# A change to a kernel

A Trainium2 kernel in Tile for eight cores. Each change is traced through the code before it is run; then its result is given, and at the end why.

## The inputs

From the reference program:

~~~python
kernel_name = 'mk_rec_standalone_d1_rec_r8_745814'
_drawn_inputs = setup_float32
def setup_float32(seed: int=0):
    np.random.seed(seed)
    _w = jnp.asarray
    def _rec_inputs():
        import jax
        import jax.numpy as jnp
        _rk = jax.random.key(0)
        r_x0 = -0.000292821 + 1.00034 * jax.random.normal(jax.random.fold_in(_rk, 1), (512, 32, 64), jnp.float32)
        return r_x0
    r_x0 = _rec_inputs()
    def _L0_rec_setup():
        import jax, jax.numpy as jnp
        import numpy as np
        B, M, D = (256, 32, 64)
        SIZES = (128, 128, 128)
        def _cin(x0, Ws, bs):
            h = x0
            outs = []
            n = len(Ws)
            for i in range(n):
                H = h.shape[1]
                Wk = Ws[i].reshape(Ws[i].shape[0], H, M)
                xk = jax.nn.relu(jnp.einsum('bhd,bmd,ohm->bod', h, x0, Wk) + bs[i][None, :, None])
                if i != n - 1:
                    half = xk.shape[1] // 2
                    outs.append(xk[:, :half])
                    h = xk[:, half:]
                else:
                    outs.append(xk)
            return jnp.concatenate([o.sum(axis=-1) for o in outs], axis=1)
        key = jax.random.key(0)
        ks = jax.random.split(key, 7)
        x0 = jax.random.normal(ks[0], (B, M, D), dtype=jnp.float32)
        inp = {'x0': x0}
        prev = M
        for i, s in enumerate(SIZES):
            inp[f'W{i + 1}'] = jax.random.normal(ks[1 + 2 * i], (s, prev * M), dtype=jnp.float32) * 0.05
            inp[f'b{i + 1}'] = jnp.zeros((s,), dtype=jnp.float32)
            prev = s // 2 if i != len(SIZES) - 1 else s
        return inp
    _L0_rec_all = _L0_rec_setup()
    _L0_rec_in = {k: v for k, v in _L0_rec_all.items() if k in ('W1', 'b1', 'W2', 'b2', 'W3', 'b3')}
    del _L0_rec_all
    return {'r_x0': r_x0, 'L0_rec_W1': _L0_rec_in['W1'], 'L0_rec_b1': _L0_rec_in['b1'], 'L0_rec_W2': _L0_rec_in['W2'], 'L0_rec_b2': _L0_rec_in['b2'], 'L0_rec_W3': _L0_rec_in['W3'], 'L0_rec_b3': _L0_rec_in['b3']}
def setup_float32(seed=0):
    import zlib
    import numpy as np
    out = dict(_drawn_inputs(seed))
    spreads = {'L0_rec_b1': (0.0, 0.34), 'L0_rec_b2': (0.0, 0.398), 'L0_rec_b3': (0.0, 0.358)}
    factors = {}
    for name, (base, spread) in spreads.items():
        noise = np.random.default_rng([zlib.crc32(name.encode()), seed]).standard_normal(out[name].shape)
        drawn = base * np.exp(spread * noise) if base else spread * noise
        out[name] = jnp.asarray(drawn.astype(out[name].dtype))
    for name, factor in factors.items():
        out[name] = (out[name] * factor).astype(out[name].dtype)
    return out
def setup_inputs():
    return {k: jnp.asarray(v).astype(jnp.bfloat16) for k, v in setup_float32(0).items()}
~~~

## The kernel

This version passes the check below.

~~~python
import concourse.bass as bass
from concourse import mybir
from concourse.masks import make_identity
BF = mybir.dt.bfloat16
F32 = mybir.dt.float32
ALU = mybir.AluOpType
ACT = mybir.ActivationFunctionType
AX = mybir.AxisListType
NCH = 8
CW = 512
def input_shard_spec():
    return {"r_x0": (("core_a", "core_b", "hbm"), None, None)}
def view(t, off, dims):
    base = t[:]
    return bass.AP(base.tensor, base.offset + off, [list(base.ap[0])] + [list(d) for d in dims])
def kernel(tc, ins, outs):
    nc = tc.nc
    with (
        tc.sbuf_pool(name="const", bufs=1) as cp,
        tc.sbuf_pool(name="bp", bufs=4) as bp,
        tc.sbuf_pool(name="b1p", bufs=3) as b1p,
        tc.sbuf_pool(name="zp", bufs=9) as zp,
        tc.sbuf_pool(name="zgp", bufs=10) as zgp,
        tc.sbuf_pool(name="ap", bufs=3) as ap_,
        tc.psum_pool(name="psb", bufs=8) as psb,
        tc.tile_pool(name="dram", bufs=1, space=bass.MemoryType.DRAM) as dp,
        tc.manual_schedule(),
        nc.allow_low_precision(reason="bf16 operands; sums are fp32 inside, stored at output precision"),
    ):
        body(tc, nc, ins, outs, cp, bp, b1p, zp, zgp, ap_, psb, dp)
def body(tc, nc, ins, outs, cp, bp, b1p, zp, zgp, ap_, psb, dp):
    x, out = ins["r_x0"], outs[0]
    W1, W2, W3 = ins["L0_rec_W1"], ins["L0_rec_W2"], ins["L0_rec_W3"]
    xt = x[:, :, :].rearrange("b m d -> m b d")
    xm = dp.tile([48, 4096], BF, name="xm")
    b10 = cp.tile([128, 4, CW], BF, name="b10")
    xr01 = cp.tile([32, 2, CW], BF, name="xr01")
    xr0 = cp.tile([128, 2, CW], BF, name="xr0")
    xr1 = cp.tile([128, 2, CW], BF, name="xr1")
    zr01 = cp.tile([128, 2, CW], BF, name="zr01")
    zr = cp.tile([128, 2, CW], BF, name="zr")
    w1 = cp.tile([128, 32, 32], BF, name="w1")
    w2 = cp.tile([128, 4096], BF, name="w2")
    w3 = cp.tile([128, 4096], BF, name="w3")
    braw = cp.tile([128, 3], BF, name="braw")
    bias = cp.tile([128, 3], F32, name="bias")
    ident = cp.tile([128, 128], BF, name="ident")
    id2 = cp.tile([128, 64], BF, name="id2")
    E = cp.tile([128, 8, 128], BF, name="E")
    S = cp.tile([128, 4, 128], BF, name="S")
    xs = cp.tile([128, CW], BF, name="xs")
    warm = cp.tile([128, CW], BF, name="warm")
    wx = cp.tile([128, 49, 48], BF, name="wx")
    V = cp.tile([128, 20, 32], BF, name="V")
    w1T = cp.tile([128, 5, 128], BF, name="w1T")
    wT = [cp.tile([128, 16, 128], BF, name=f"wT{i}") for i in range(2)]
    acc12 = cp.tile([128, 64], BF, name="acc12")
    acc3 = cp.tile([128, 64], BF, name="acc3")
    xmf = xm[:, :]
    def bd(v, d=64):
        return v.rearrange("m (b d) -> m b d", d=64)
    def xrows(row, dims, lo, n):
        return bass.AP(xmf.tensor, xmf.offset + row * 4096 + lo, [list(d) for d in dims] + [[1, n]])
    A2 = [None] * NCH
    A3 = [None] * NCH
    S12 = [None] * NCH
    B = [None] * NCH
    B1 = [None] * NCH
    P1 = [None] * NCH
    P2 = [None] * NCH
    Z1 = [None] * NCH
    Z2 = [None] * NCH
    Z3 = [None] * NCH
    def stage_x(lo, hi):
        b = slice(lo // 64, hi // 64)
        nc.sync.dma_start(out=bd(xm[0:32, lo:hi]), in_=xt[:, b])
        nc.sync.dma_start(out=bd(xm[32:48, lo:hi]), in_=xt[0:16, b])
    def load_l1(c, last=nc.sync):
        lo = c * CW
        b1 = b1p.tile([128, 4, CW], BF, name="b1")
        for t, (row, step) in enumerate(((0, 0), (1, 4), (1, 0), (3, 4))):
            (nc.sync if t < 3 else last).dma_start(
                out=b1[:, t], in_=xrows(row, [[step * 4096, 4], [4096, 32]], lo, CW)
            )
        if c == 1:
            nc.sync.dma_start(out=xr01[:, 1], in_=xrows(16, [[4096, 32]], lo, CW))
        B1[c] = b1
    def load_b(c, k=0, n=16):
        lo = c * CW
        if B[c] is None:
            B[c] = bp.tile([128, 16, CW], BF, name="b")
        step = min(n, 8)
        for k0 in range(k, k + n, step):
            for j in range(2):
                nc.sync.dma_start(
                    out=B[c][64 * j : 64 * j + 64, k0 : k0 + step],
                    in_=xrows(16 * j + k0, [[0, 64], [4096, step]], lo, CW),
                )
    sel = {}
    def sel_mm(c, ks):
        for k in ks:
            p = psb.tile([128, CW], F32, name="pb")
            nc.tensor.matmul(p[:], E[:, k], B1[c][:, 0], start=True, stop=True)
            sel[c, k] = p
    def sel_cp(c, ks):
        for k in ks:
            nc.scalar.copy(out=B[c][:, k], in_=sel.pop((c, k))[:])
    def sel_b(c, ks):
        for k in ks:
            sel_mm(c, (k,))
            sel_cp(c, (k,))
    def rem_mm(c, g, zz):
        P1[c] = psb.tile([128, CW], F32, name="pb")
        rs = slice(32 * g, 32 * g + 32)
        nc.tensor.matmul(P1[c][:], w1T[rs, 4], zz, start=True, stop=False, tile_position=(32 * g, 0))
    def rem01(c, eng):
        eng.tensor_tensor(
            out=zr01[0:32, c], in0=B1[c][0:32, 0], in1=xr01[:, c], op=ALU.mult
        )
    def load_xr(q, c, n):
        for xr, row in ((xr0, 0), (xr1, 16)):
            nc.sync.dma_start(out=xr[0 : 32 * n, q], in_=xrows(row, [[CW, n], [4096, 32]], c * CW, CW))
    def rem(q, n):
        nc.vector.tensor_tensor(
            out=zr[0 : 32 * n, q], in0=xr0[0 : 32 * n, q], in1=xr1[0 : 32 * n, q], op=ALU.mult
        )
    def rem_mms(q, c, n):
        for g in range(n):
            rem_mm(c + g, g, zr[32 * g : 32 * g + 32, q])
    def z1(c):
        z, b1 = zp.tile([128, 4, CW], BF, name="z"), B1[c]
        nc.vector.tensor_tensor(out=z[:, 0:3], in0=b1[:, 0:3], in1=b1[:, 1:4], op=ALU.mult)
        nc.vector.tensor_tensor(out=z[:, 3], in0=b1[:, 3], in1=b1[:, 0], op=ALU.mult)
        Z1[c] = z
    def l1(c, late=None):
        l1_mm(c, late)
        l1_act(c)
    def l1_mm(c, late=None):
        if late is not None:
            P1[c] = psb.tile([128, CW], F32, name="pb")
        p = P1[c]
        for i, t in enumerate(range(4)):
            nc.tensor.matmul(p[:], w1T[:, t], Z1[c][:, t], start=late is not None and i == 0, stop=late is None and i == 3)
        if late is not None:
            nc.tensor.matmul(p[:], w1T[:, 4], late, start=False, stop=True)
    def l1_act(c):
        p = P1[c]
        a2 = ap_.tile([128, CW], BF, name="a2")
        nc.scalar.activation(a2[0:64], p[64:128], ACT.Relu, bias=bias[64:128, 0:1])
        nc.scalar.activation(a2[64:128], p[64:128], ACT.Relu, bias=bias[64:128, 0:1])
        A2[c] = a2
    def s1(c):
        s12 = ap_.tile([128, CW], BF, name="s12")
        nc.scalar.activation(s12[0:64], P1[c][0:64], ACT.Relu, bias=bias[0:64, 0:1])
        S12[c] = s12
    def prod_v(c, a, ks):
        n, k = len(ks), ks[0]
        z = zp.tile([128, 4, CW], BF, name="z")
        nc.vector.tensor_tensor(
            out=z[:, 0:n], in0=a[:].unsqueeze(1).broadcast_to([128, n, CW]), in1=B[c][:, k : k + n], op=ALU.mult
        )
        return [(k + i, z[:, i]) for i in range(n)]
    def prod_g(c, a, k):
        zg = zgp.tile([128, CW], BF, name="zg")
        nc.gpsimd.tensor_tensor(out=zg[:], in0=a[:], in1=B[c][:, k], op=ALU.mult)
        return [(k, zg[:])]
    def prods(c, a, npool, low=False, mid={}):
        zs, zd = [], []
        kp = range(0, npool) if low else range(16 - npool, 16)
        lo, hi = (npool, 16) if low else (0, 16 - npool)
        for k in kp:
            zs += prod_g(c, a, k)
        for i, k in enumerate(range(lo, hi, 4)):
            zd += prod_v(c, a, range(k, min(k + 4, hi)))
            if i in mid:
                mid[i]()
        return zd + zs
    def macs(p, w, zz, between):
        for i, (k, z) in enumerate(zz):
            nc.tensor.matmul(p[:], wT[w][:, k], z, start=i == 0, stop=i == 15)
            if i in between:
                between[i]()
    def l2(c, between={}, s=True):
        p = psb.tile([128, CW], F32, name="pb")
        P2[c] = p
        macs(p, 0, Z2[c], between)
        a3 = ap_.tile([128, CW], BF, name="a3")
        nc.scalar.activation(a3[0:64], p[64:128], ACT.Relu, bias=bias[64:128, 1:2])
        nc.scalar.activation(a3[64:128], p[64:128], ACT.Relu, bias=bias[64:128, 1:2])
        A3[c] = a3
        if s:
            s2(c)
    def s2(c):
        nc.scalar.activation(S12[c][64:128], P2[c][0:64], ACT.Relu, bias=bias[0:64, 1:2])
    def l3(c, between={}):
        p = psb.tile([128, CW], F32, name="pb")
        macs(p, 1, Z3[c], between)
        r = ap_.tile([128, CW], BF, name="r3")
        for b in range(8):
            nc.scalar.activation(
                r[:, 64 * b : 64 * b + 64], p[:, 64 * b : 64 * b + 64], ACT.Relu,
                bias=bias[:, 2:3], accum_out=acc3[:, 8 * c + b : 8 * c + b + 1],
            )
    def red(c):
        nc.vector.tensor_reduce(
            out=acc12[:, 8 * c : 8 * c + 8], in_=S12[c][:].rearrange("p (b d) -> p b d", d=64), axis=AX.X, op=ALU.add
        )
    def wtrans(i, hf):
        w = (w2, w3)[i]
        pt = psb.tile([128, 1024], BF, name="pb")
        for kk in range(8):
            k = 8 * hf + kk
            nc.tensor.transpose(pt[:, 128 * kk : 128 * kk + 128], w[:, k : k + 32 * 127 + 1 : 32], ident[:])
        return pt
    def wcopy(i, hf, pt, eng):
        eng(out=wT[i][:, 8 * hf : 8 * hf + 8], in_=pt[:].rearrange("p (t o) -> p t o", o=128))
    nc.gpsimd.dma_start(out=w1[:], in_=W1[:, :])
    nc.sync.dma_start(out=bd(xs[0:32, :]), in_=xt[:, 0:8])
    stage_x(0, 1024)
    nc.scalar.preload_act_table(ACT.Relu)
    nc.sync.dma_start(out=w2[:, 2032:4080], in_=W2[:, :])
    nc.sync.dma_start(out=bd(xr01[0:16, 0]), in_=xt[16:32, 0:8])
    nc.sync.dma_start(out=bd(xr01[16:32, 0]), in_=xt[0:16, 0:8])
    nc.vector.memset(warm[:], 0.0)
    nc.gpsimd.memset(ident[:], 0.0)
    make_identity(nc, ident[:], nomemset=True)
    nc.vector.memset(xs[32:64, :], 0.0)
    nc.vector.memset(xs[64:128, :], 0.0)
    nc.vector.memset(S[:], 0.0)
    pw = psb.tile([128, CW], F32, name="pb")
    for _ in range(6):
        nc.tensor.matmul(pw[:], warm[:, 0:128], warm[:], start=True, stop=True)
    nc.vector.tensor_reduce(
        out=id2[:, 0:32], in_=ident[:].rearrange("p (r c) -> p c r", r=4), axis=AX.X, op=ALU.add
    )
    nc.vector.tensor_copy(out=id2[:, 32:64], in_=id2[:, 0:32])
    idb = id2[0:32, :]
    for t, (step, g) in enumerate(((1, 0), (2, 4))):
        nc.vector.tensor_copy(
            out=S[0:32, t:4:2].rearrange("p t (g i) -> p t g i", g=4),
            in_=bass.AP(idb.tensor, idb.offset + t, [list(idb.ap[0]), [step, 2], [g, 4], [1, 32]]),
        )
    nc.gpsimd.memset(E[:], 0.0)
    src = ident[0:32, :]
    src = bass.AP(src.tensor, src.offset, [list(src.ap[0]), [1, 8], [16, 2], [0, 64]])
    nc.gpsimd.tensor_copy(out=E[0:32].rearrange("p k (j h) -> p k j h", j=2), in_=src)
    nc.vector.memset(zr01[32:64], 0.0)
    nc.vector.memset(zr01[64:128], 0.0)
    nc.gpsimd.tensor_copy(out=wx[:, 0:32, 32:48], in_=w1[:, :, 0:16])
    load_l1(1, nc.gpsimd)
    nc.gpsimd.dma_start(out=braw[:, 0:1], in_=ins["L0_rec_b1"][:].unsqueeze(1))
    load_b(0, 8, 4)
    load_b(0, 12, 4)
    for i, n in enumerate(("L0_rec_b2", "L0_rec_b3")):
        nc.sync.dma_start(out=braw[:, i + 1 : i + 2], in_=ins[n][:].unsqueeze(1))
    load_b(1, 8, 8)
    stage_x(1024, 2048)
    nc.sync.dma_start(out=w3[:, 2032:4080], in_=W3[:, :])
    load_b(1, 4, 4)
    load_l1(2)
    load_xr(0, 2, 2)
    load_b(2)
    load_l1(3)
    stage_x(2048, 4096)
    load_b(3)
    nc.gpsimd.tensor_copy(out=w2[:, 0:2032], in_=w2[:, 2032:4064])
    B1[0] = b10
    for t in range(4):
        p = psb.tile([128, CW], F32, name="pb")
        nc.tensor.matmul(p[:], S[:, t], xs[:], start=True, stop=True)
        nc.scalar.copy(out=b10[:, t], in_=p[:])
    nc.vector.tensor_copy(out=wx[:, 0:32, 0:32], in_=w1[:])
    nc.vector.tensor_copy(out=wx[:, 32:48, 0:32], in_=w1[:, 0:16, :])
    nc.vector.tensor_copy(out=wx[:, 32:48, 32:33], in_=w1[:, 0:16, 0:1])
    nc.vector.tensor_copy(out=wx[:, 32, 33:48], in_=w1[:, 0, 1:16])
    for t0, step, off, s0 in ((0, 384, 0, 1), (128, 128, 49, 0)):
        nc.vector.tensor_tensor(
            out=view(V, t0, [[step, 2], [32, 4], [1, 32]]),
            in0=view(wx, off + s0, [[2, 2], [4, 4], [49, 32]]),
            in1=view(wx, off + 48 * s0, [[96, 2], [192, 4], [49, 32]]),
            op=ALU.add,
        )
    nc.vector.tensor_copy(out=V[:, 4, :], in_=view(wx, 49, [[49, 32]]))
    nc.vector.tensor_copy(out=V[:, 16:20, :], in_=view(wx, 16, [[0, 4], [49, 32]]))
    z = zp.tile([128, 4, CW], BF, name="z")
    for t in range(4):
        nc.vector.tensor_tensor(out=z[:, t], in0=b10[:, t], in1=b10[:, (t + 1) % 4], op=ALU.mult)
    rem01(0, nc.vector)
    nc.vector.tensor_copy(out=bias[:, 0:1], in_=braw[:, 0:1])
    sel_mm(0, (0, 1))
    pt = psb.tile([128, 1024], BF, name="pb")
    for t in range(5):
        nc.tensor.transpose(
            pt[:, 128 * t : 128 * t + 128], V[:, 4 * t : 4 * t + 4, :].rearrange("p s i -> p (s i)"), ident[:]
        )
    nc.scalar.copy(out=w1T[:], in_=pt[:, 0:640].rearrange("p (t o) -> p t o", o=128))
    Z1[0] = z
    sel_cp(0, (0, 1))
    sel_mm(0, (2, 3, 4, 5, 6))
    l1(0, late=zr01[:, 0])
    sel_cp(0, (2, 3, 4))
    z1(1)
    rem01(1, nc.gpsimd)
    pt0 = wtrans(0, 0)
    pt1 = wtrans(0, 1)
    sel_cp(0, (5, 6))
    l1_mm(1, late=zr01[:, 1])
    sel_b(0, (7,))
    wcopy(0, 0, pt0, nc.vector.tensor_copy)
    zP = prod_g(0, A2[0], 0) + prod_g(0, A2[0], 1)
    zA = prod_v(0, A2[0], (2, 3))
    wcopy(0, 1, pt1, nc.vector.tensor_copy)
    l1_act(1)
    zC = prod_v(0, A2[0], range(8, 12))
    nc.vector.tensor_copy(out=bias[:, 1:3], in_=braw[:, 1:3])
    zB = prod_v(0, A2[0], range(4, 8))
    zD = prod_v(0, A2[0], range(12, 14))
    zQ = prod_g(0, A2[0], 14) + prod_g(0, A2[0], 15)
    Z2[0] = zA + zP + zC + zB + zD + zQ
    l2(0, {1: lambda: sel_b(1, (0, 1)), 3: lambda: sel_b(1, (2, 3))}, s=False)
    s1(0)
    zP = sum((prod_g(1, A2[1], k) for k in range(13, 16)), [])
    zC = prod_v(1, A2[1], range(8, 12))
    zA = prod_v(1, A2[1], range(0, 4))
    nc.vector.tensor_copy(out=w3[:, 0:2032], in_=w3[:, 2032:4064])
    zD = prod_v(1, A2[1], range(12, 13))
    zQ = sum((prod_g(0, A3[0], k) for k in range(12, 16)), [])
    zB = prod_v(1, A2[1], range(4, 8))
    Z2[1] = zC + zA + zD + zP + zB
    def w3prep():
        pt0 = wtrans(1, 0)
        wcopy(1, 0, pt0, nc.scalar.copy)
        pt1 = wtrans(1, 1)
        wcopy(1, 1, pt1, nc.vector.tensor_copy)
    z3A = prod_v(0, A3[0], range(0, 4))
    l2(1, {7: w3prep}, s=False)
    s2(0)
    s1(1)
    s2(1)
    z1(2)
    rem(0, 2)
    z3B = prod_v(0, A3[0], range(4, 8))
    z3C = prod_v(0, A3[0], range(8, 12))
    Z3[0] = z3A + z3B + z3C + zQ
    l3(0, {3: lambda: (rem_mms(0, 2, 2), l1(2))})
    s1(2)
    Z3[1] = prods(1, A3[1], 4)
    Z2[2] = prods(2, A2[2], 4, mid={0: lambda: z1(3)})
    l3(1, {11: lambda: l1(3)})
    l2(2)
    s1(3)
    red(0)
    red(1)
    load_l1(4)
    load_xr(1, 4, 4)
    load_b(4)
    Z2[3] = prods(3, A2[3], 4, low=True)
    z1(4)
    load_l1(5)
    l2(3)
    load_b(5)
    Z3[2] = prods(2, A3[2], 4, mid={0: lambda: rem(1, 4)})
    l3(2, {7: lambda: (rem_mms(1, 4, 4), l1(4))})
    s1(4)
    red(2)
    Z3[3] = prods(3, A3[3], 4)
    z1(5)
    l3(3, {11: lambda: l1(5)})
    s1(5)
    red(3)
    Z2[4] = prods(4, A2[4], 4, low=True)
    load_l1(6)
    l2(4)
    load_b(6)
    Z2[5] = prods(5, A2[5], 4, low=True)
    z1(6)
    load_l1(7)
    every = [cp.tile([48, 8, 256], BF, name="every0"), cp.tile([16, 8, 256], BF, name="every1")]
    fins = [cp.tile([48, 256], BF, name="fin0"), cp.tile([16, 256], BF, name="fin1")]
    def fin_half(i, lo, n, which):
        pf = psb.tile([128, 1024], BF, name="pb")
        nc.tensor.transpose(pf[0:n, 0:128], (acc12, acc3)[which][:, lo : lo + n], ident[:])
        nc.vector.tensor_copy(out=fins[i][:, 128 * which : 128 * which + 128], in_=pf[0:n, 0:128])
    def last_l3(c):
        r = ap_.tile([128, CW], BF, name="r3")
        for lo, n in ((0, 256), (256, 128), (384, 64), (448, 64)):
            p = psb.tile([128, 256], F32, name="pb")
            for i, (k, z) in enumerate(Z3[c]):
                nc.tensor.matmul(p[:, 0:n], wT[1][:, k], z[:, lo : lo + n], start=i == 0, stop=i == 15)
            col = 8 * c + lo // 64
            if lo != 384:
                for b in range(n // 64):
                    nc.scalar.activation(
                        r[:, lo + 64 * b : lo + 64 * b + 64], p[:, 64 * b : 64 * b + 64], ACT.Relu,
                        bias=bias[:, 2:3], accum_out=acc3[:, col + b : col + b + 1],
                    )
            else:
                nc.vector.tensor_scalar(
                    out=r[:, lo : lo + n], in0=p[:, 0:n], scalar1=bias[:, 2:3], scalar2=0.0, op0=ALU.add, op1=ALU.max
                )
                nc.vector.tensor_reduce(
                    out=acc3[:, col : col + 1], in_=r[:, lo : lo + n].rearrange("p (b d) -> p b d", d=64),
                    axis=AX.X, op=ALU.add,
                )
            if lo == 0:
                fin_half(1, 48, 16, 0)
    def send(cc, i):
        inc = cc.remote_dma_broadcast_einops(
            every[i][:], fins[i][:], remote_sem=cc.sems[i], repeat="R p f -> S p R f"
        )
        cc.wait_inc(cc.sems[i], inc, acquire=[every[i][:]])
    def store(i, lo, n):
        nc.sync.dma_start(out=out[:, :].rearrange("(r p) f -> p r f", r=8)[lo : lo + n], in_=every[i][:])
    def period(p, between=None):
        Z3[p - 1] = prods(p - 1, A3[p - 1], 4)
        l2(p, {7: lambda: l1(p + 1)} if p + 1 < NCH else {})
        if p + 1 < NCH:
            s1(p + 1)
        if p == NCH - 1:
            between()
        if p + 1 < NCH:
            Z2[p + 1] = prods(p + 1, A2[p + 1], 4, low=True)
        if p + 2 < NCH:
            z1(p + 2)
        red(p - 1)
        if p + 2 < NCH:
            load_b(p + 2)
        l3(p - 1)
    for p in range(5, NCH - 1):
        period(p)
    with tc.collective(replica_groups=[list(range(8))], shared_outs=[every[0][:], every[1][:]], sems=2) as cc:
        def early():
            fin_half(0, 0, 48, 0)
            fin_half(0, 0, 48, 1)
            send(cc, 0)
            store(0, 0, 48)
        period(NCH - 1, early)
        Z3[7] = prods(7, A3[7], 3)
        red(7)
        last_l3(7)
        fin_half(1, 48, 16, 1)
        send(cc, 1)
        store(1, 48, 16)
~~~

## The check

Each version is built for the chip and then run in the instruction-level simulator with its race detector on. The run must end, and the outputs must be finite and agree with the reference within bounds. A version can fail by a data race, a semaphore race, a deadlock, NaN or inf, wrong values, a read of memory that it has not written, or a refusal by the build. The simulator fills memory that was never written with NaN and refuses most reads of bytes that still belong to an earlier tile. Tile gives a tile its slot at its first write; tiles of one tag take their slots in the order in which the code first writes them, while other ready work may be reordered; a deadlock over slots is found when the kernel is built.

## Change 1, to the kernel above

~~~diff
--- before.py
+++ after.py
@@ -9,7 +9,8 @@
 NCH = 8
 CW = 512
 def input_shard_spec():
-    return {"r_x0": (("core_a", "core_b", "hbm"), None, None)}
+    cores = ("core_a", "core_b", "hbm")
+    return {"r_x0": (cores, None, None), "L0_rec_W2": (cores, None), "L0_rec_W3": (cores, None)}
 def view(t, off, dims):
     base = t[:]
     return bass.AP(base.tensor, base.offset + off, [list(base.ap[0])] + [list(d) for d in dims])
@@ -40,8 +41,11 @@
     zr01 = cp.tile([128, 2, CW], BF, name="zr01")
     zr = cp.tile([128, 2, CW], BF, name="zr")
     w1 = cp.tile([128, 32, 32], BF, name="w1")
-    w2 = cp.tile([128, 4096], BF, name="w2")
-    w3 = cp.tile([128, 4096], BF, name="w3")
+    wq = [cp.tile([64, 1024], BF, name=f"wq{i}") for i in range(2)]
+    wmine = [cp.tile([128, 256], BF, name=f"wmine{i}") for i in range(2)]
+    wall = [cp.tile([128, 8, 256], BF, name=f"wall{i}") for i in range(2)]
+    every = [cp.tile([48, 8, 256], BF, name="every0"), cp.tile([16, 8, 256], BF, name="every1")]
+    fins = [cp.tile([48, 256], BF, name="fin0"), cp.tile([16, 256], BF, name="fin1")]
     braw = cp.tile([128, 3], BF, name="braw")
     bias = cp.tile([128, 3], F32, name="bias")
     ident = cp.tile([128, 128], BF, name="ident")
@@ -53,7 +57,6 @@
     wx = cp.tile([128, 49, 48], BF, name="wx")
     V = cp.tile([128, 20, 32], BF, name="V")
     w1T = cp.tile([128, 5, 128], BF, name="w1T")
-    wT = [cp.tile([128, 16, 128], BF, name=f"wT{i}") for i in range(2)]
     acc12 = cp.tile([128, 64], BF, name="acc12")
     acc3 = cp.tile([128, 64], BF, name="acc3")
     xmf = xm[:, :]
@@ -177,7 +180,7 @@
         return zd + zs
     def macs(p, w, zz, between):
         for i, (k, z) in enumerate(zz):
-            nc.tensor.matmul(p[:], wT[w][:, k], z, start=i == 0, stop=i == 15)
+            nc.tensor.matmul(p[:], wcols(w, k), z, start=i == 0, stop=i == 15)
             if i in between:
                 between[i]()
     def l2(c, between={}, s=True):
@@ -205,230 +208,235 @@
         nc.vector.tensor_reduce(
             out=acc12[:, 8 * c : 8 * c + 8], in_=S12[c][:].rearrange("p (b d) -> p b d", d=64), axis=AX.X, op=ALU.add
         )
-    def wtrans(i, hf):
-        w = (w2, w3)[i]
+    def load_w(i):
+        W = (W2, W3)[i][:, :]
+        for hq in range(2):
+            nc.sync.dma_start(
+                out=wq[i][32 * hq : 32 * hq + 32, 0:1023],
+                in_=bass.AP(W.tensor, W.offset + 1024 * hq, [[1, 2], [2048, 16], [1, 1023]]),
+            )
+    def turn_w(i):
+        for j in range(2):
+            nc.vector.transpose(
+                out=wmine[i][64 * j : 64 * j + 64].rearrange("p (k o) -> p k o", o=32),
+                in_=view(wq[i], 16 * j, [[2, 8], [32, 32]]),
+            )
+    def send_w(cc, i):
+        inc = cc.remote_dma_broadcast_einops(
+            wall[i][:], wmine[i][:], remote_sem=cc.sems[2 + i], repeat="R p f -> S p R f"
+        )
+        cc.wait_inc(cc.sems[2 + i], inc, acquire=[wall[i][:]])
+    def wcols(w, k):
+        return wall[w][:, :, 16 * k : 16 * k + 16]
+    shared = [every[0][:], every[1][:], wall[0][:], wall[1][:]]
+    with tc.collective(replica_groups=[list(range(8))], shared_outs=shared, sems=4) as cc:
+        nc.gpsimd.dma_start(out=w1[:], in_=W1[:, :])
+        nc.sync.dma_start(out=bd(xs[0:32, :]), in_=xt[:, 0:8])
+        stage_x(0, 1024)
+        nc.scalar.preload_act_table(ACT.Relu)
+        load_w(0)
+        nc.sync.dma_start(out=bd(xr01[0:16, 0]), in_=xt[16:32, 0:8])
+        nc.sync.dma_start(out=bd(xr01[16:32, 0]), in_=xt[0:16, 0:8])
+        nc.vector.memset(warm[:], 0.0)
+        nc.gpsimd.memset(ident[:], 0.0)
+        make_identity(nc, ident[:], nomemset=True)
+        nc.vector.memset(xs[32:64, :], 0.0)
+        nc.vector.memset(xs[64:128, :], 0.0)
+        nc.vector.memset(S[:], 0.0)
+        pw = psb.tile([128, CW], F32, name="pb")
+        for _ in range(6):
+            nc.tensor.matmul(pw[:], warm[:, 0:128], warm[:], start=True, stop=True)
+        nc.vector.tensor_reduce(
+            out=id2[:, 0:32], in_=ident[:].rearrange("p (r c) -> p c r", r=4), axis=AX.X, op=ALU.add
+        )
+        nc.vector.tensor_copy(out=id2[:, 32:64], in_=id2[:, 0:32])
+        idb = id2[0:32, :]
+        for t, (step, g) in enumerate(((1, 0), (2, 4))):
+            nc.vector.tensor_copy(
+                out=S[0:32, t:4:2].rearrange("p t (g i) -> p t g i", g=4),
+                in_=bass.AP(idb.tensor, idb.offset + t, [list(idb.ap[0]), [step, 2], [g, 4], [1, 32]]),
+            )
+        nc.gpsimd.memset(E[:], 0.0)
+        src = ident[0:32, :]
+        src = bass.AP(src.tensor, src.offset, [list(src.ap[0]), [1, 8], [16, 2], [0, 64]])
+        nc.gpsimd.tensor_copy(out=E[0:32].rearrange("p k (j h) -> p k j h", j=2), in_=src)
+        nc.vector.memset(zr01[32:64], 0.0)
+        nc.vector.memset(zr01[64:128], 0.0)
+        nc.gpsimd.tensor_copy(out=wx[:, 0:32, 32:48], in_=w1[:, :, 0:16])
+        load_l1(1, nc.gpsimd)
+        nc.gpsimd.dma_start(out=braw[:, 0:1], in_=ins["L0_rec_b1"][:].unsqueeze(1))
+        load_w(1)
+        load_b(0, 8, 4)
+        load_b(0, 12, 4)
+        for i, n in enumerate(("L0_rec_b2", "L0_rec_b3")):
+            nc.sync.dma_start(out=braw[:, i + 1 : i + 2], in_=ins[n][:].unsqueeze(1))
+        load_b(1, 8, 8)
+        stage_x(1024, 2048)
+        load_b(1, 4, 4)
+        load_l1(2)
+        load_xr(0, 2, 2)
+        load_b(2)
+        load_l1(3)
+        load_b(3, 0, 8)
+        stage_x(2048, 4096)
+        load_b(3, 8, 8)
+        B1[0] = b10
+        for t in range(4):
+            p = psb.tile([128, CW], F32, name="pb")
+            nc.tensor.matmul(p[:], S[:, t], xs[:], start=True, stop=True)
+            nc.scalar.copy(out=b10[:, t], in_=p[:])
+        nc.vector.tensor_copy(out=wx[:, 0:32, 0:32], in_=w1[:])
+        nc.vector.tensor_copy(out=wx[:, 32:48, 0:32], in_=w1[:, 0:16, :])
+        nc.vector.tensor_copy(out=wx[:, 32:48, 32:33], in_=w1[:, 0:16, 0:1])
+        nc.vector.tensor_copy(out=wx[:, 32, 33:48], in_=w1[:, 0, 1:16])
+        for t0, step, off, s0 in ((0, 384, 0, 1), (128, 128, 49, 0)):
+            nc.vector.tensor_tensor(
+                out=view(V, t0, [[step, 2], [32, 4], [1, 32]]),
+                in0=view(wx, off + s0, [[2, 2], [4, 4], [49, 32]]),
+                in1=view(wx, off + 48 * s0, [[96, 2], [192, 4], [49, 32]]),
+                op=ALU.add,
+            )
+        nc.vector.tensor_copy(out=V[:, 4, :], in_=view(wx, 49, [[49, 32]]))
+        turn_w(0)
+        send_w(cc, 0)
+        nc.vector.tensor_copy(out=V[:, 16:20, :], in_=view(wx, 16, [[0, 4], [49, 32]]))
+        z = zp.tile([128, 4, CW], BF, name="z")
+        for t in range(4):
+            nc.vector.tensor_tensor(out=z[:, t], in0=b10[:, t], in1=b10[:, (t + 1) % 4], op=ALU.mult)
+        rem01(0, nc.vector)
+        nc.vector.tensor_copy(out=bias[:, 0:1], in_=braw[:, 0:1])
+        sel_mm(0, (0, 1))
         pt = psb.tile([128, 1024], BF, name="pb")
-        for kk in range(8):
-            k = 8 * hf + kk
-            nc.tensor.transpose(pt[:, 128 * kk : 128 * kk + 128], w[:, k : k + 32 * 127 + 1 : 32], ident[:])
-        return pt
-    def wcopy(i, hf, pt, eng):
-        eng(out=wT[i][:, 8 * hf : 8 * hf + 8], in_=pt[:].rearrange("p (t o) -> p t o", o=128))
-    nc.gpsimd.dma_start(out=w1[:], in_=W1[:, :])
-    nc.sync.dma_start(out=bd(xs[0:32, :]), in_=xt[:, 0:8])
-    stage_x(0, 1024)
-    nc.scalar.preload_act_table(ACT.Relu)
-    nc.sync.dma_start(out=w2[:, 2032:4080], in_=W2[:, :])
-    nc.sync.dma_start(out=bd(xr01[0:16, 0]), in_=xt[16:32, 0:8])
-    nc.sync.dma_start(out=bd(xr01[16:32, 0]), in_=xt[0:16, 0:8])
-    nc.vector.memset(warm[:], 0.0)
-    nc.gpsimd.memset(ident[:], 0.0)
-    make_identity(nc, ident[:], nomemset=True)
-    nc.vector.memset(xs[32:64, :], 0.0)
-    nc.vector.memset(xs[64:128, :], 0.0)
-    nc.vector.memset(S[:], 0.0)
-    pw = psb.tile([128, CW], F32, name="pb")
-    for _ in range(6):
-        nc.tensor.matmul(pw[:], warm[:, 0:128], warm[:], start=True, stop=True)
-    nc.vector.tensor_reduce(
-        out=id2[:, 0:32], in_=ident[:].rearrange("p (r c) -> p c r", r=4), axis=AX.X, op=ALU.add
-    )
-    nc.vector.tensor_copy(out=id2[:, 32:64], in_=id2[:, 0:32])
-    idb = id2[0:32, :]
-    for t, (step, g) in enumerate(((1, 0), (2, 4))):
-        nc.vector.tensor_copy(
-            out=S[0:32, t:4:2].rearrange("p t (g i) -> p t g i", g=4),
-            in_=bass.AP(idb.tensor, idb.offset + t, [list(idb.ap[0]), [step, 2], [g, 4], [1, 32]]),
-        )
-    nc.gpsimd.memset(E[:], 0.0)
-    src = ident[0:32, :]
-    src = bass.AP(src.tensor, src.offset, [list(src.ap[0]), [1, 8], [16, 2], [0, 64]])
-    nc.gpsimd.tensor_copy(out=E[0:32].rearrange("p k (j h) -> p k j h", j=2), in_=src)
-    nc.vector.memset(zr01[32:64], 0.0)
-    nc.vector.memset(zr01[64:128], 0.0)
-    nc.gpsimd.tensor_copy(out=wx[:, 0:32, 32:48], in_=w1[:, :, 0:16])
-    load_l1(1, nc.gpsimd)
-    nc.gpsimd.dma_start(out=braw[:, 0:1], in_=ins["L0_rec_b1"][:].unsqueeze(1))
-    load_b(0, 8, 4)
-    load_b(0, 12, 4)
-    for i, n in enumerate(("L0_rec_b2", "L0_rec_b3")):
-        nc.sync.dma_start(out=braw[:, i + 1 : i + 2], in_=ins[n][:].unsqueeze(1))
-    load_b(1, 8, 8)
-    stage_x(1024, 2048)
-    nc.sync.dma_start(out=w3[:, 2032:4080], in_=W3[:, :])
-    load_b(1, 4, 4)
-    load_l1(2)
-    load_xr(0, 2, 2)
-    load_b(2)
-    load_l1(3)
-    stage_x(2048, 4096)
-    load_b(3)
-    nc.gpsimd.tensor_copy(out=w2[:, 0:2032], in_=w2[:, 2032:4064])
-    B1[0] = b10
-    for t in range(4):
-        p = psb.tile([128, CW], F32, name="pb")
-        nc.tensor.matmul(p[:], S[:, t], xs[:], start=True, stop=True)
-        nc.scalar.copy(out=b10[:, t], in_=p[:])
-    nc.vector.tensor_copy(out=wx[:, 0:32, 0:32], in_=w1[:])
-    nc.vector.tensor_copy(out=wx[:, 32:48, 0:32], in_=w1[:, 0:16, :])
-    nc.vector.tensor_copy(out=wx[:, 32:48, 32:33], in_=w1[:, 0:16, 0:1])
-    nc.vector.tensor_copy(out=wx[:, 32, 33:48], in_=w1[:, 0, 1:16])
-    for t0, step, off, s0 in ((0, 384, 0, 1), (128, 128, 49, 0)):
-        nc.vector.tensor_tensor(
-            out=view(V, t0, [[step, 2], [32, 4], [1, 32]]),
-            in0=view(wx, off + s0, [[2, 2], [4, 4], [49, 32]]),
-            in1=view(wx, off + 48 * s0, [[96, 2], [192, 4], [49, 32]]),
-            op=ALU.add,
-        )
-    nc.vector.tensor_copy(out=V[:, 4, :], in_=view(wx, 49, [[49, 32]]))
-    nc.vector.tensor_copy(out=V[:, 16:20, :], in_=view(wx, 16, [[0, 4], [49, 32]]))
-    z = zp.tile([128, 4, CW], BF, name="z")
-    for t in range(4):
-        nc.vector.tensor_tensor(out=z[:, t], in0=b10[:, t], in1=b10[:, (t + 1) % 4], op=ALU.mult)
-    rem01(0, nc.vector)
-    nc.vector.tensor_copy(out=bias[:, 0:1], in_=braw[:, 0:1])
-    sel_mm(0, (0, 1))
-    pt = psb.tile([128, 1024], BF, name="pb")
-    for t in range(5):
-        nc.tensor.transpose(
-            pt[:, 128 * t : 128 * t + 128], V[:, 4 * t : 4 * t + 4, :].rearrange("p s i -> p (s i)"), ident[:]
-        )
-    nc.scalar.copy(out=w1T[:], in_=pt[:, 0:640].rearrange("p (t o) -> p t o", o=128))
-    Z1[0] = z
-    sel_cp(0, (0, 1))
-    sel_mm(0, (2, 3, 4, 5, 6))
-    l1(0, late=zr01[:, 0])
-    sel_cp(0, (2, 3, 4))
-    z1(1)
-    rem01(1, nc.gpsimd)
-    pt0 = wtrans(0, 0)
-    pt1 = wtrans(0, 1)
-    sel_cp(0, (5, 6))
-    l1_mm(1, late=zr01[:, 1])
-    sel_b(0, (7,))
-    wcopy(0, 0, pt0, nc.vector.tensor_copy)
-    zP = prod_g(0, A2[0], 0) + prod_g(0, A2[0], 1)
-    zA = prod_v(0, A2[0], (2, 3))
-    wcopy(0, 1, pt1, nc.vector.tensor_copy)
-    l1_act(1)
-    zC = prod_v(0, A2[0], range(8, 12))
-    nc.vector.tensor_copy(out=bias[:, 1:3], in_=braw[:, 1:3])
-    zB = prod_v(0, A2[0], range(4, 8))
-    zD = prod_v(0, A2[0], range(12, 14))
-    zQ = prod_g(0, A2[0], 14) + prod_g(0, A2[0], 15)
-    Z2[0] = zA + zP + zC + zB + zD + zQ
-    l2(0, {1: lambda: sel_b(1, (0, 1)), 3: lambda: sel_b(1, (2, 3))}, s=False)
-    s1(0)
-    zP = sum((prod_g(1, A2[1], k) for k in range(13, 16)), [])
-    zC = prod_v(1, A2[1], range(8, 12))
-    zA = prod_v(1, A2[1], range(0, 4))
-    nc.vector.tensor_copy(out=w3[:, 0:2032], in_=w3[:, 2032:4064])
-    zD = prod_v(1, A2[1], range(12, 13))
-    zQ = sum((prod_g(0, A3[0], k) for k in range(12, 16)), [])
-    zB = prod_v(1, A2[1], range(4, 8))
-    Z2[1] = zC + zA + zD + zP + zB
-    def w3prep():
-        pt0 = wtrans(1, 0)
-        wcopy(1, 0, pt0, nc.scalar.copy)
-        pt1 = wtrans(1, 1)
-        wcopy(1, 1, pt1, nc.vector.tensor_copy)
-    z3A = prod_v(0, A3[0], range(0, 4))
-    l2(1, {7: w3prep}, s=False)
-    s2(0)
-    s1(1)
-    s2(1)
-    z1(2)
-    rem(0, 2)
-    z3B = prod_v(0, A3[0], range(4, 8))
-    z3C = prod_v(0, A3[0], range(8, 12))
-    Z3[0] = z3A + z3B + z3C + zQ
-    l3(0, {3: lambda: (rem_mms(0, 2, 2), l1(2))})
-    s1(2)
-    Z3[1] = prods(1, A3[1], 4)
-    Z2[2] = prods(2, A2[2], 4, mid={0: lambda: z1(3)})
-    l3(1, {11: lambda: l1(3)})
-    l2(2)
-    s1(3)
-    red(0)
-    red(1)
-    load_l1(4)
-    load_xr(1, 4, 4)
-    load_b(4)
-    Z2[3] = prods(3, A2[3], 4, low=True)
-    z1(4)
-    load_l1(5)
-    l2(3)
-    load_b(5)
-    Z3[2] = prods(2, A3[2], 4, mid={0: lambda: rem(1, 4)})
-    l3(2, {7: lambda: (rem_mms(1, 4, 4), l1(4))})
-    s1(4)
-    red(2)
-    Z3[3] = prods(3, A3[3], 4)
-    z1(5)
-    l3(3, {11: lambda: l1(5)})
-    s1(5)
-    red(3)
-    Z2[4] = prods(4, A2[4], 4, low=True)
-    load_l1(6)
-    l2(4)
-    load_b(6)
-    Z2[5] = prods(5, A2[5], 4, low=True)
-    z1(6)
-    load_l1(7)
-    every = [cp.tile([48, 8, 256], BF, name="every0"), cp.tile([16, 8, 256], BF, name="every1")]
-    fins = [cp.tile([48, 256], BF, name="fin0"), cp.tile([16, 256], BF, name="fin1")]
-    def fin_half(i, lo, n, which):
-        pf = psb.tile([128, 1024], BF, name="pb")
-        nc.tensor.transpose(pf[0:n, 0:128], (acc12, acc3)[which][:, lo : lo + n], ident[:])
-        nc.vector.tensor_copy(out=fins[i][:, 128 * which : 128 * which + 128], in_=pf[0:n, 0:128])
-    def last_l3(c):
-        r = ap_.tile([128, CW], BF, name="r3")
-        for lo, n in ((0, 256), (256, 128), (384, 64), (448, 64)):
-            p = psb.tile([128, 256], F32, name="pb")
-            for i, (k, z) in enumerate(Z3[c]):
-                nc.tensor.matmul(p[:, 0:n], wT[1][:, k], z[:, lo : lo + n], start=i == 0, stop=i == 15)
-            col = 8 * c + lo // 64
-            if lo != 384:
-                for b in range(n // 64):
-                    nc.scalar.activation(
-                        r[:, lo + 64 * b : lo + 64 * b + 64], p[:, 64 * b : 64 * b + 64], ACT.Relu,
-                        bias=bias[:, 2:3], accum_out=acc3[:, col + b : col + b + 1],
+        for t in range(5):
+            nc.tensor.transpose(
+                pt[:, 128 * t : 128 * t + 128], V[:, 4 * t : 4 * t + 4, :].rearrange("p s i -> p (s i)"), ident[:]
+            )
+        nc.scalar.copy(out=w1T[:], in_=pt[:, 0:640].rearrange("p (t o) -> p t o", o=128))
+        Z1[0] = z
+        sel_cp(0, (0, 1))
+        sel_mm(0, (2, 3, 4, 5, 6))
+        l1(0, late=zr01[:, 0])
+        sel_cp(0, (2, 3, 4))
+        z1(1)
+        rem01(1, nc.gpsimd)
+        sel_cp(0, (5, 6))
+        l1_mm(1, late=zr01[:, 1])
+        sel_b(0, (7,))
+        turn_w(1)
+        zP = prod_g(0, A2[0], 0)
+        zQ = prod_g(0, A2[0], 13) + prod_g(0, A2[0], 14) + prod_g(0, A2[0], 15)
+        zA = prod_v(0, A2[0], (1,))
+        zC = prod_v(0, A2[0], range(8, 12))
+        zA2 = prod_v(0, A2[0], (2, 3))
+        l1_act(1)
+        nc.vector.tensor_copy(out=bias[:, 1:3], in_=braw[:, 1:3])
+        zB = prod_v(0, A2[0], range(4, 8))
+        zD = prod_v(0, A2[0], range(12, 13))
+        Z2[0] = zA + zP + zA2 + zC + zB + zD + zQ
+        l2(0, {1: lambda: sel_b(1, (0, 1)), 3: lambda: sel_b(1, (2, 3))}, s=False)
+        s1(0)
+        send_w(cc, 1)
+        zP = sum((prod_g(1, A2[1], k) for k in range(13, 16)), [])
+        zC = prod_v(1, A2[1], range(8, 12))
+        zA = prod_v(1, A2[1], range(0, 4))
+        zD = prod_v(1, A2[1], range(12, 13))
+        zQ = sum((prod_g(0, A3[0], k) for k in range(12, 16)), [])
+        zB = prod_v(1, A2[1], range(4, 8))
+        Z2[1] = zC + zA + zD + zP + zB
+        z3A = prod_v(0, A3[0], range(0, 4))
+        l2(1, s=False)
+        s2(0)
+        s1(1)
+        s2(1)
+        z1(2)
+        rem(0, 2)
+        z3B = prod_v(0, A3[0], range(4, 8))
+        z3C = prod_v(0, A3[0], range(8, 12))
+        Z3[0] = z3A + z3B + z3C + zQ
+        l3(0, {3: lambda: (rem_mms(0, 2, 2), l1(2))})
+        s1(2)
+        Z3[1] = prods(1, A3[1], 4)
+        Z2[2] = prods(2, A2[2], 4, mid={0: lambda: z1(3)})
+        l3(1, {11: lambda: l1(3)})
+        l2(2)
+        s1(3)
+        red(0)
+        red(1)
+        load_l1(4)
+        load_xr(1, 4, 4)
+        load_b(4)
+        Z2[3] = prods(3, A2[3], 4, low=True)
+        z1(4)
+        load_l1(5)
+        l2(3)
+        load_b(5)
+        Z3[2] = prods(2, A3[2], 4, mid={0: lambda: rem(1, 4)})
+        l3(2, {7: lambda: (rem_mms(1, 4, 4), l1(4))})
+        s1(4)
+        red(2)
+        Z3[3] = prods(3, A3[3], 4)
+        z1(5)
+        l3(3, {11: lambda: l1(5)})
+        s1(5)
+        red(3)
+        Z2[4] = prods(4, A2[4], 4, low=True)
+        load_l1(6)
+        l2(4)
+        load_b(6)
+        Z2[5] = prods(5, A2[5], 4, low=True)
+        z1(6)
+        load_l1(7)
+        def fin_half(i, lo, n, which):
+            pf = psb.tile([128, 1024], BF, name="pb")
+            nc.tensor.transpose(pf[0:n, 0:128], (acc12, acc3)[which][:, lo : lo + n], ident[:])
+            nc.vector.tensor_copy(out=fins[i][:, 128 * which : 128 * which + 128], in_=pf[0:n, 0:128])
+        def last_l3(c):
+            r = ap_.tile([128, CW], BF, name="r3")
+            for lo, n in ((0, 256), (256, 128), (384, 64), (448, 64)):
+                p = psb.tile([128, 256], F32, name="pb")
+                for i, (k, z) in enumerate(Z3[c]):
+                    nc.tensor.matmul(p[:, 0:n], wcols(1, k), z[:, lo : lo + n], start=i == 0, stop=i == 15)
+                col = 8 * c + lo // 64
+                if lo != 384:
+                    for b in range(n // 64):
+                        nc.scalar.activation(
+                            r[:, lo + 64 * b : lo + 64 * b + 64], p[:, 64 * b : 64 * b + 64], ACT.Relu,
+                            bias=bias[:, 2:3], accum_out=acc3[:, col + b : col + b + 1],
+                        )
+                else:
+                    nc.vector.tensor_scalar(
+                        out=r[:, lo : lo + n], in0=p[:, 0:n], scalar1=bias[:, 2:3], scalar2=0.0, op0=ALU.add, op1=ALU.max
                     )
-            else:
-                nc.vector.tensor_scalar(
-                    out=r[:, lo : lo + n], in0=p[:, 0:n], scalar1=bias[:, 2:3], scalar2=0.0, op0=ALU.add, op1=ALU.max
-                )
-                nc.vector.tensor_reduce(
-                    out=acc3[:, col : col + 1], in_=r[:, lo : lo + n].rearrange("p (b d) -> p b d", d=64),
-                    axis=AX.X, op=ALU.add,
-                )
-            if lo == 0:
-                fin_half(1, 48, 16, 0)
-    def send(cc, i):
-        inc = cc.remote_dma_broadcast_einops(
-            every[i][:], fins[i][:], remote_sem=cc.sems[i], repeat="R p f -> S p R f"
-        )
-        cc.wait_inc(cc.sems[i], inc, acquire=[every[i][:]])
-    def store(i, lo, n):
-        nc.sync.dma_start(out=out[:, :].rearrange("(r p) f -> p r f", r=8)[lo : lo + n], in_=every[i][:])
-    def period(p, between=None):
-        Z3[p - 1] = prods(p - 1, A3[p - 1], 4)
-        l2(p, {7: lambda: l1(p + 1)} if p + 1 < NCH else {})
-        if p + 1 < NCH:
-            s1(p + 1)
-        if p == NCH - 1:
-            between()
-        if p + 1 < NCH:
-            Z2[p + 1] = prods(p + 1, A2[p + 1], 4, low=True)
-        if p + 2 < NCH:
-            z1(p + 2)
-        red(p - 1)
-        if p + 2 < NCH:
-            load_b(p + 2)
-        l3(p - 1)
-    for p in range(5, NCH - 1):
-        period(p)
-    with tc.collective(replica_groups=[list(range(8))], shared_outs=[every[0][:], every[1][:]], sems=2) as cc:
+                    nc.vector.tensor_reduce(
+                        out=acc3[:, col : col + 1], in_=r[:, lo : lo + n].rearrange("p (b d) -> p b d", d=64),
+                        axis=AX.X, op=ALU.add,
+                    )
+                if lo == 0:
+                    fin_half(1, 48, 16, 0)
+        def send(cc, i):
+            inc = cc.remote_dma_broadcast_einops(
+                every[i][:], fins[i][:], remote_sem=cc.sems[i], repeat="R p f -> S p R f"
+            )
+            cc.wait_inc(cc.sems[i], inc, acquire=[every[i][:]])
+        def store(i, lo, n):
+            nc.sync.dma_start(out=out[:, :].rearrange("(r p) f -> p r f", r=8)[lo : lo + n], in_=every[i][:])
+        def period(p, between=None):
+            Z3[p - 1] = prods(p - 1, A3[p - 1], 4)
+            l2(p, {7: lambda: l1(p + 1)} if p + 1 < NCH else {})
+            if p + 1 < NCH:
+                s1(p + 1)
+            if p == NCH - 1:
+                between()
+            if p + 1 < NCH:
+                Z2[p + 1] = prods(p + 1, A2[p + 1], 4, low=True)
+            if p + 2 < NCH:
+                z1(p + 2)
+            red(p - 1)
+            if p + 2 < NCH:
+                load_b(p + 2)
+            l3(p - 1)
+        for p in range(5, NCH - 1):
+            period(p)
         def early():
             fin_half(0, 0, 48, 0)
             fin_half(0, 0, 48, 1)
~~~

### Trace

1. The hunks, in order.
   - `input_shard_spec` now also shards `L0_rec_W2` and `L0_rec_W3` on dim 0.
   - Tiles `w2`, `w3` and `wT` go. `wq`, `wmine` and `wall` (two each) come, and `every` and `fins` move up.
   - `macs` and `last_l3` take the stationary operand from `wcols(w, k)`.
   - `wtrans`, `wcopy` and `w3prep` go. `load_w`, `turn_w`, `send_w` and `wcols` come.
   - The collective opens before all the work, with four shared tiles and `sems=4`.
   - `load_b(3)` is split around `stage_x(2048, 4096)`.
   - The chunk 0 products are regrouped, which touches tags `z` and `zg`; tag `pb` loses four tiles.

2. Sharding and bounds. W2 is 128 by 64\*32 = 2048, so each of eight cores holds 16 rows of 2048, and W3 likewise. `load_w` reads `W.offset + 1024 * hq` with `[[1, 2], [2048, 16], [1, 1023]]`. The largest index is 15\*2048 + 1024 + 1 + 1022 = 32767, the last element of the 32768. The destination is 32 partitions by 1023, and 2\*16 = 32. Splitting partitions over two source dims is the shape `xrows` gives `load_l1`. The two source rows overlap by one shift; the Trainium skill says a DMA source may repeat elements and only a destination may not. In bounds.

3. Is any unwritten byte of `wq` read? Column 1023 is never written. `turn_w` reads `16 * j` plus `[[2, 8], [32, 32]]`, whose maximum is 16 + 14 + 992 = 1022. All 64 partitions are written by `hq` 0 and 1. Column 1023 stays untouched.

4. Do the new weights equal the old ones? Old: `w2[o, c]` is W[o, c] for c < 2032 and W[o, c-2032] above. Transposing columns k + 32p gives, for p < 64, W[o, 32p+k], and for p ≥ 64, W[o, 32(p-64)+16+k].
   New: `wq[32hq+16s+o, f]` = W[o, 1024hq+s+f]. The Trainium skill says the VectorE transpose works on independent 32×32 blocks. Block a of quadrant hq thus lands at `wmine[64j+32hq+b, 32a+16s+o]` = W[o, 1024hq + s + 16j + 2a + 32b].
   With p = 64j+32hq+b and k = 2a+s this is W[o, 32(p mod 64) + 16(p div 64) + k] at column 16k+o. First: p=0, k=0 gives W[o,0]. Middle: p=70, k=5 (j=1, b=6, a=2, s=1) gives 1+16+4+192 = 213, and the old formula gives 32\*6+16+5 = 213. Last: p=127, k=15 gives 1024+1+16+14+992 = 2047, and the old gives 2016+16+15 = 2047. Equal.

5. Does rank order match row order? `wall[w][:, :, 16 * k : 16 * k + 16]` orders columns as 16R + o, so R must be the shard index. `store` already lays `every`, gathered by the same einops string and group, into `"(r p) f -> p r f"`, which must follow the `r_x0` shard order over the same core tuple. The weights use that tuple, so the same R picks the same shard.

6. Operand legality. `wcols` is [128, 8, 16]: partitions from dim 0, later dims stepping 256 and 1 inside a row of 2048, with 128 columns in all, within the array. `nc.vector.transpose` reads and writes 2-byte SBUF data with shapes [64, 8, 32] on both sides, one input, output starting at partition 0 or 64. Both dims are multiples of 32. The printed lines do not show how the builder treats a stationary operand of two free dims; nothing shown forbids it, and some doubt stays.

7. The exchange. Who writes `wall` before `l2(0)` reads it? `send_w` broadcasts `wmine[i]` into every core's `wall[i]`, and `cc.wait_inc(..., acquire=[wall[i][:]])` precedes `l2(0)` for i=0 and `l3(0)` for i=1 in the code. `wall` is in `shared_outs`. Indices 2 and 3 fit `sems=4`, and indices 0 and 1 remain with `send`, so no two exchanges share a semaphore, the hazard the Trainium skill describes for DMA counts. Nothing but the broadcasts writes `wall`, and each half of `wmine[i]` is written once, before its send. Ordered.

8. Can the waits form a cycle across cores? Every core runs one order: send 2, wait 2, send 3, wait 3, then 0 and 1. Send 2 needs `turn_w(0)`, which needs only `load_w(0)` and earlier vector work on local inputs. Send 3 needs `turn_w(1)`, after `z1(1)` and `b10` products; none reads `wall[1]`. `send_w(cc, 1)` stands after `l2(0)`, which needs only exchange 2. Whatever engine holds the waits, each follows its own send. No cycle.

9. Product regrouping. `zA` k=1, `zP` 0, `zA2` 2 and 3, `zC` 8–11, `zB` 4–7, `zD` 12, `zQ` 13–15: 1+1+2+4+4+1+3 = 16 distinct, so `i == 15` is the last. `prod_v` with `(1,)` has n=1, and B[0] slices 0–7 come from `sel_cp`, which the code places earlier.

10. Slots of `z`, nine, now one tile more. Order: Z1[0], Z1[1], zA, zC, zA2, zB, zD, zC(1), zA(1) fill nine. The tenth, zD(1), needs Z1[0], read by `l1(0)`; the eleventh Z1[1], read by `l1_mm(1)`; the twelfth, z3A, needs zA, read in `l2(0)`. All readers are earlier in the code. Middle: Z2[4]'s three take the last Z2[3] tile and the first two of Z3[2], read in `l2(3)` and `l3(2)`, earlier. Last: Z3[7] takes four tiles, over Z3[5] and the first of Z2[7], read in `l3(5)` and `l2(7)`, earlier. `zg` still has 4 + 3 + 4, so its eleventh waits for k=0 of `l2(0)`, before A3[0] exists anyway. No deadlock.

11. Slots of `pb`, eight. P1[0] is fourteenth, over the transpose tile, copied first. P1[1] takes sel 0's, sel 7 takes sel 1's, P2[0] takes sel 2's. P2[1], twenty-second, takes sel 7's, copied earlier. P1[3] in `l3(0)` takes the slot of chunk 1's sel 2, copied in `l2(0)`. Later, `early`'s first tile takes P2[4]'s, read in `l2(4)`. Closed.

12. `load_b(3, 0, 8)` reads columns 1536–2047, staged by `stage_x(1024, 2048)`; rows reach 16+7, then 31. Chunks 4 to 7 come after `stage_x(2048, 4096)`. SBUF: 24576 bytes per partition leave and 4096 + 1024 + 8192 arrive, a fall.

13. Weighing. Every suspicion above closes. The riskiest new access is the matmul read of `wall` through `wcols`, written by eight peers; the line `cc.wait_inc(cc.sems[2 + i], inc, acquire=[wall[i][:]])` orders it. What remains is builder acceptance of the new operand shapes and of the early collective, which no printed line contradicts. The version is forecast to pass.

Verdict before the run: it passes the check (chance of passing: 79 in 100).

### Result

The version was refused by the build.

~~~text
AssertionError: matmul: the stationary operand (lhsT) lowers to [[2048, 128], [256, 8], [1, 16]], which must be a [K, M] pattern with exactly one free dimension (got 3 dims including the partition dim); slice or rearrange lhsT so its free dims merge (the compiler back end: "RHS AP can only have one free dimension")
~~~

## Trying a fix

The message says that the lhsT of a matmul lowers to [[2048, 128], [256, 8], [1, 16]] and may have only one free dimension. `wcols` returns `wall[w][:, :, 16 * k : 16 * k + 16]`: output 16R + o lies at 256R + 16k + o, so 16 columns of step 1 cannot merge with 8 of step 256. Both users, `macs` and `last_l3`, take it. A repair has to place output 16R + o at one uniform step. Storing it at 16(16R + o) + k gives step 16 and count 128, leaving the exchange as it is. `turn_w` can write that order if partition 2o + s of a quadrant holds row o shifted by 8s: block a then goes to 8(2o + s) + a = 16o + k, with k = 8s + a.

~~~diff
--- before.py
+++ after.py
@@ -213,12 +213,12 @@
         for hq in range(2):
             nc.sync.dma_start(
-                out=wq[i][32 * hq : 32 * hq + 32, 0:1023],
-                in_=bass.AP(W.tensor, W.offset + 1024 * hq, [[1, 2], [2048, 16], [1, 1023]]),
+                out=wq[i][32 * hq : 32 * hq + 32, 0:1016],
+                in_=bass.AP(W.tensor, W.offset + 1024 * hq, [[2048, 16], [8, 2], [1, 1016]]),
             )
     def turn_w(i):
         for j in range(2):
             nc.vector.transpose(
-                out=wmine[i][64 * j : 64 * j + 64].rearrange("p (k o) -> p k o", o=32),
-                in_=view(wq[i], 16 * j, [[2, 8], [32, 32]]),
+                out=wmine[i][64 * j : 64 * j + 64].rearrange("p (q a) -> p a q", a=8),
+                in_=view(wq[i], 16 * j, [[1, 8], [32, 32]]),
             )
     def send_w(cc, i):
@@ -228,5 +228,5 @@
         cc.wait_inc(cc.sems[2 + i], inc, acquire=[wall[i][:]])
     def wcols(w, k):
-        return wall[w][:, :, 16 * k : 16 * k + 16]
+        return view(wall[w], k, [[16, 128]])
     shared = [every[0][:], every[1][:], wall[0][:], wall[1][:]]
     with tc.collective(replica_groups=[list(range(8))], shared_outs=shared, sems=4) as cc:
~~~

`wcols` now has one free dimension, [16, 128], ending at 15 + 2032 = 2047. The largest source index stays 30720 + 1024 + 8 + 1015 = 32767, and `turn_w` reads up to 16 + 7 + 992 = 1015, the last loaded column. No tile grows. The new risk is the transpose output of step 8, besides any fault of the early exchange that the refusal hid. The values agree on paper, so passing is likelier. Chance of passing: 74 in 100.

The patched version passed the check.

The patched version passed: the run confirms that `view(wall[w], k, [[16, 128]])` builds as a stationary operand and that the new order gives values within bounds; it was not run on a chip. The patch cures the fault for the check and keeps the sharded weights and the exchange. It gives up only columns 1016 to 1022 of `wq`, which nothing reads now. The changes to `load_w`, `turn_w` and `wcols` were run only together, so none is proven alone.

## Why change 1 failed

The rule comes from the message: a matmul's stationary operand is a `[K, M]` pattern with exactly one free dimension. Two free dims of count above 1 merge only where the outer step equals the inner step times the inner count. Before the change, `wT[w][:, k]` was 128 contiguous columns of one tile, hence one free dim.

On a chip. The build refuses this version, so no program exists and nothing reaches a chip.

The trace in hindsight. Step 6 went wrong. It wrote the pattern out, "[128, 8, 16]: partitions from dim 0, later dims stepping 256 and 1", and then closed on "nothing shown forbids it, and some doubt stays". It assumed that a stationary operand may have as many free dims as another operand.

The printed code offered a warning: stationary operands of the passing kernel such as `wT[w][:, k]`, `w1T[:, t]`, `E[:, k]` and `S[:, t]` have one free dim each. The Trainium skill's TensorE page describes fast weight load by a single column step, which hints at the rule.

Step 13 then says "Every suspicion above closes", although step 6 had left this one open, and forecasts a pass on that footing.

Step 8 treats the `cc.wait_inc` calls as waits taken in turn on an engine. By default such a call executes nothing; later accesses to the buffers in `acquire` wait. Its finding of no cycle is unaffected, and the patched version has the same calls.

To carry over. When a change feeds a matmul's stationary operand from a gathered or re-laid-out tile, write out its lowered [step, count] pairs and check that the free dims merge into one, that is, for two dims of count above 1, that the outer step equals the inner step times the inner count.
